# A change to a kernel

A Trainium2 kernel in raw Bass for eight cores. Each change is traced through the code before it is run; then its result is given, and at the end why.

## The inputs

From the reference program:

~~~python
kernel_name = 'mk_xattn_ffn_d2_seqx_r8_8f30dc'
~~~

The reference program's inputs, by name, type and shape, before any split over the cores:

~~~text
x: float32 [8, 128, 512]
ctx_4096: float32 [8, 128, 512]
mask_Bx1x4096_ff1: float32 [8, 1, 512]
mask_1x1xSxS2_ff0: float32 [1, 1, 128, 128]
L0_xattn_Wq: float32 [64, 128]
L0_xattn_bq: float32 [64]
L0_xattn_Wk: float32 [64, 128]
L0_xattn_bk: float32 [64]
L0_xattn_Wv: float32 [64, 128]
L0_xattn_bv: float32 [64]
L0_xattn_Wo: float32 [128, 64]
L0_xattn_bo: float32 [128]
L0_ffn_w_gate: float32 [1376, 512]
L0_ffn_w_up: float32 [1376, 512]
L0_ffn_w_down: float32 [512, 1376]
L1_xattn_Wq: float32 [4096, 512]
L1_xattn_Wk: float32 [1024, 512]
L1_xattn_Wv: float32 [1024, 512]
L1_xattn_Wo: float32 [512, 4096]
L1_xattn_q_norm_w: float32 [128]
L1_xattn_k_norm_w: float32 [128]
L1_ffn_w12: float32 [1024, 512]
L1_ffn_b12: float32 [1024]
L1_ffn_w3: float32 [512, 512]
L1_ffn_b3: float32 [512]
~~~

## The kernel

This version passes the check below. Parts that the changes do not touch are left out, as marked.

~~~python
from contextlib import ExitStack
import concourse.bass as bass
from concourse import mybir
F32 = mybir.dt.float32
FR = mybir.dt.float32r
ACT = mybir.ActivationFunctionType
ALU = mybir.AluOpType
AX_X = mybir.AxisListType.X
CORES = 8
P = 128
D = 512
KC = D // P
EPS = 1e-5
H0, DH0 = 8, 8
E0 = H0 * DH0
STACK = 32
NPATCH = D // P
MASKED = -1e30
LARGEST = 3e38
KVH, GROUP, HD = 8, 4, 128
INTER = 1376
NBLK = -(-INTER // D)
LASTW = INTER - (NBLK - 1) * D
STREAM = (["k0", "k1", "g0", "u0", "g1", "u1", "d0", "g2", "u2", "d1", "d2", "v0", "q0", "q1", "q2", "q3", "v1"]
          + [n for g in range(4, KVH) for n in (f"q{g}", f"o{g - 4}")]
          + [f"o{g}" for g in range(KVH - 4, KVH)] + ["G", "U", "D"])
AT = {name: i for i, name in enumerate(STREAM)}
WHOLE = ("k0", "k1", "v0", "v1")
WIDTH = {"g2": LASTW, "u2": LASTW}
PARTS = {"d2": -(-LASTW // P)}
STAGES, SPLITS = 10, 4
UNSPLIT = WHOLE + ("g0", "u0", "q0", "q1", "D")
FULL_OUT = (2, 3)
SPLIT = [n for n in STREAM if n not in UNSPLIT]
SPLIT_AT = {name: i for i, name in enumerate(SPLIT)}
SPLIT_PARTS = {name: (2, KC) if name == "G" else
               (0, 2) if name[0] == "o" and int(name[1]) not in FULL_OUT else
               (0, PARTS.get(name, KC)) for name in SPLIT}
UNITS = [(name, a, min(a + 2, SPLIT_PARTS[name][1])) for name in SPLIT for a in range(*SPLIT_PARTS[name], 2)]
def is_split(name, p):
    first, end = SPLIT_PARTS.get(name, (0, 0))
    return first <= p < end
def done_count(name, part=None):
    return max(i + 1 for i, (n, a, b) in enumerate(UNITS) if n == name and (part is None or a <= part < b))
def used(name):
    return AT[name] + 1
def turned_parts(n):
    return n + 1 + (n >= NBLK - 1)
DOWN = ["d0", "d1", "d2"]
GATE = ["g0", "g1", "g2"]
UP = ["u0", "u1", "u2"]
HALF = D // 2
BIAS_STEPS = (3, 4, 5)
STEPS = KVH + 3
MADE_TO = (("q3", 0), ("q4", 2), ("q5", 2), ("q6", 2), ("q7", 2), ("o4", 0), ("o5", 0), ("o6", 0), ("o7", 0), ("U", 0),
           ("U", 2))
def whole_outs(g):
    return sum(n not in FULL_OUT for n in range(g + 1))
def units_ahead(s):
    return done_count(*MADE_TO[s]) - (done_count(*MADE_TO[s - 1]) if s else done_count("q2"))
FILL = 13
def wait(eng, sem, value):
    if value > 0:
        eng.wait_ge(sem, value)
def build(nc, A, out):
    with ExitStack() as ctx:
        def alloc(stack):
            return lambda name, shape, dt=F32: stack.enter_context(nc.sbuf_tensor(name, shape, dt))
        ps = ctx.enter_context(nc.psum_tensor("ps", [P, 8, 512], F32))
        g_ = alloc(ctx)
        with nc.sbuf_tensor("stage", [P, STAGES, KC, D], F32) as stage:
            pass
        w_lo = g_("w_lo", [P, STAGES, KC, D], FR)
        w_hi = g_("w_hi", [P, SPLITS, KC, D], FR)
        x = g_("x", [P, D])
        xn = g_("xn", [P, D])
        hT = g_("hT", [P, KC, P])
        hT_hi = g_("hT_hi", [P, KC, P], FR)
        hT_lo = g_("hT_lo", [P, KC, P], FR)
        ctxT = g_("ctxT", [P, KC, P])
        ident = g_("ident", [P, P])
        neghalf = g_("neghalf", [P, KVH])
        stats = g_("stats", [P, 2, 6])
        sums = g_("sums", [P, 4])
# ... lines 85 to 98 left out
        ones = g_("ones", [1, P])
        ones_r = g_("ones_r", [1, P], FR)
        with ExitStack() as l0:
            a_ = alloc(l0)
# ... lines 103 to 120 left out
            o_raw = a_("o_raw", [P, 2, 4, P])
            rden0 = a_("rden0", [P, 2, 4 * GROUP])
            o_tile = a_("o_tile", [P, NPATCH, E0])
            gel = a_("gel", [P, 2, P])
# ... lines 125 to 129 left out
        with ExitStack() as l1:
# ... lines 131 to 134 left out
            with nc.sbuf_tensor("bias_in", [1, 3 * D], F32) as bias_in:
                pass
            bias_lo = a_("bias_lo", [1, 3 * D], FR)
            bias_hi = a_("bias_hi", [1, 3 * D], FR)
            silu = a_("silu", [P, 2, D])
            gated = a_("gated", [P, 2, D])
            gT = a_("gT", [P, KC, P])
            gT_hi = a_("gT_hi", [P, 2, KC, P], FR)
            gT_lo = a_("gT_lo", [P, 2, KC, P], FR)
            q_sq = a_("q_sq", [P, GROUP, HD])
            q_norm = a_("q_norm", [P, 2, GROUP, HD])
            qT = a_("qT", [P, 2, GROUP, P])
            qsum = a_("qsum", [P, GROUP])
            qvar = a_("qvar", [P, GROUP])
            rq = a_("rq", [P, GROUP])
            prob = a_("prob", [P, 2, GROUP, P])
            negmax = a_("negmax", [P, 2, GROUP])
            den = a_("den", [P, 2, GROUP])
            rden = a_("rden", [P, 2, GROUP])
            pT = a_("pT", [P, 2, GROUP, P])
            oT = a_("oT", [P, 2, 2, P])
            oT_hi = a_("oT_hi", [P, 2, GROUP, P], FR)
            oT_lo = a_("oT_lo", [P, 2, GROUP, P], FR)
        names = """x_in wst_in early_in ctxT_in ctx_in value_in late_in att_in out_written
            ident_zero ident_ready const_ready zeros_ready
            chunk_used
            stats_ready half_mean_ready squares_ready centered_ready mean_ready var_ready ln_rstd xn_ready ln_turned hT_ready hT_hi_ready hT_lo_ready hi_ready lo_ready q_eps_ready
            sel_zero sel_built sel_ready ones_built key_ready lo_bias_ready mask_step_ready
            mask_ready factor_ready neg_hi_ready k_stack_done q_stack_done k_stack_ready q_stack_ready q_max_ready
            v0_done v0_ready vaug_zero vaug_ready neg_zero s0_done max0_ready max_turned st0_done exp0_ready pv0_done
            o_raw_ready o_raw_turned rden0_ready o0_ready oT0_done gelu_ready wo0_done out_masked_ready half0_ready x_ready
            k_copied v_copied ksq_ready ksum_ready kvar_ready krstd_ready knorm_ready kT_done kT_copied
            silu_ready gated_ready g_turned gT_ready gT_hi_ready gT_lo_ready
            sq_ready qsum_ready qvar_ready rq_ready qnorm_ready q_turned qT_ready
            s_done masked_ready exp_ready rden_ready pn_ready p_turned pT_ready
            pv_done oT_ready oT_hi_ready oT_lo_ready oT_rest_ready
            bias_hi_ready bias_lo_ready neg_mask_ready""".split()
        S = {n: ctx.enter_context(nc.semaphore(n)) for n in names}
        k0_in = [ctx.enter_context(nc.semaphore(f"k0_in{p}")) for p in range(KC)]
        w_in = [ctx.enter_context(nc.semaphore(f"w_in{i}")) for i in range(STAGES)]
        K0_BANK, Q0_BANK, V0_BANK = 4, 6, 3
        S_BANKS = 0, 2, 4, 2
        MAX_BANKS = 0, 2
        ST_BANKS = 0, 4, 2, 0
        PV0_BANKS, TURN0_BANKS = (4, 2), (5, 3)
        KV_BANKS = 7, 6, 2, 6
        LN_BANKS = 4, 5
        GT_BANK, DOWN_BANK = 6, 7
        KT_BANKS = 4, 5
        Q_BANKS = 0, 1, 7
        G1T_BANKS = 6, 4
        QT_BANK, S_BANK, PT_BANK, OT_BANK, WO_BANK = 2, 3, 4, 5, 6
        def pair_cols(q):
            return slice(2 * P * q, 2 * P * (q + 1))
        def tiles(bank):
            return ps[:, bank:bank + 2, :].rearrange("p a (s n) -> p a s n", n=P)
        def heads(bank, n=GROUP):
            return ps[:, bank].rearrange("p (h d) -> p h d", h=n)
        def slot_of(name):
            return AT[name] % STAGES
        def chunk_in(eng, name):
            eng.wait_ge(w_in[slot_of(name)], 16 * (AT[name] // STAGES + (slot_of(name) > 0)))
        block = ctx.enter_context(nc.Block())
        @block.sync
        def _(sp):
            sp.dma_start(x[:], A["x"]).then_inc(S["x_in"], 16)
            sp.dma_start(wst[:], A["wst"]).then_inc(S["wst_in"], 16)
            sp.dma_start(ctx_nat[:], A["ctx"]).then_inc(S["ctx_in"], 16)
            sp.dma_start(wv0[:], A["wv0"]).then_inc(S["ctx_in"], 16)
            sp.dma_start(ctxT[:], A["ctxT"]).then_inc(S["ctxT_in"], 16)
            for p in range(KC):
                sp.dma_start(stage[:, 0, p], A["weights"][0, :, p]).then_inc(k0_in[p], 16)
            sp.dma_start(mask_b[:], A["mask"].partition_broadcast(P)).then_inc(S["late_in"], 16)
            sp.dma_start(wo0[:], A["wo0"]).then_inc(S["late_in"], 16)
            sp.dma_start(bo_col[:], A["bo0"]).then_inc(S["late_in"], 16)
            sp.dma_start(norm_w[:, 0:2], A["norm_w"]).then_inc(S["late_in"], 16)
            def chunk_load(c):
                name = STREAM[c]
                if c >= STAGES:
                    sp.wait_ge(S["chunk_used"], c - STAGES + 1)
                n, w = PARTS.get(name, KC), WIDTH.get(name, D)
                sp.dma_start(stage[:, slot_of(name), 0:n, :w], A["weights"][c, :, 0:n, :w])\
                  .then_inc(w_in[slot_of(name)], 16)
            for c in range(1, STAGES):
                chunk_load(c)
            for c in range(STAGES, len(STREAM)):
                if STREAM[c] == "q0":
                    sp.wait_ge(S["half0_ready"], 2)
                    sp.dma_start(mask1[:], A["mask1"]).then_inc(S["att_in"], 16)
# ... lines 224 to 229 left out
        def _(pool):
            V = nc.gpsimd
# ... lines 232 to 238 left out
            V.memset(neg_pad[:], 0.0).then_inc(S["neg_zero"], 1)
            pool.wait_ge(S["sel_zero"], 1)
            V.affine_select(out=sel_f32[:].rearrange("p (h c) -> p h c", c=STACK),
                            in_=sel_f32[:].rearrange("p (h c) -> p h c", c=STACK),
                            compare_op=ALU.not_equal, fill=1.0, base=-3 * DH0,
                            pattern=[[0, 4], [1, STACK]], channel_multiplier=-1).then_inc(S["sel_built"], 1)
            pool.wait_ge(S["ident_zero"], 1)
            V.affine_select(out=ident[:], in_=ident[:], compare_op=ALU.not_equal, fill=1.0, base=0,
                            pattern=[[-1, P]], channel_multiplier=1).then_inc(S["ident_ready"], 1)
            def ln_power(i):
                pool.wait_ge(S["var_ready"], i + 1)
                V.tensor_tensor(rstd[:], vareps[:], neghalf[:, 0:1], ALU.pow).then_inc(S["ln_rstd"], 1)
            pool.wait_ge(S["const_ready"], 2)
            pool.wait_ge(S["vaug_zero"], 1)
            V.memset(v_aug[:, :, :, DH0:DH0 + 1], 1.0).then_inc(S["vaug_ready"], 1)
            ln_power(0)
            ln_power(1)
            pool.wait_ge(S["k_copied"], 2)
            V.tensor_tensor(k_norm[:], k_raw[:], k_raw[:], ALU.mult).then_inc(S["ksq_ready"], 1)
            pool.wait_ge(S["kvar_ready"], 1)
            V.tensor_tensor(krstd[:], kvar[:], neghalf[:], ALU.pow).then_inc(S["krstd_ready"], 1)
            pool.wait_ge(S["krstd_ready"], 1)
            V.tensor_tensor(k_norm[:], k_raw[:], krstd[:].unsqueeze(2).broadcast_to([P, KVH, HD]), ALU.mult)\
             .then_inc(S["knorm_ready"], 1)
            for s in range(STEPS):
                if s < KVH:
                    pool.wait_ge(S["qvar_ready"], s + 1)
                    V.tensor_tensor(rq[:], qvar[:], neghalf[:, 0:GROUP], ALU.pow).then_inc(S["rq_ready"], 1)
                if 1 <= s <= KVH:
                    g = s - 1
                    pool.wait_ge(S["rden_ready"], g + 1)
                    V.tensor_tensor(prob[:, g % 2], prob[:, g % 2],
                                    rden[:, g % 2].unsqueeze(2).broadcast_to([P, GROUP, P]), ALU.mult)\
                     .then_inc(S["pn_ready"], 1)
                if s in BIAS_STEPS:
                    i = BIAS_STEPS.index(s)
                    cols = slice(i * D, (i + 1) * D)
                    pool.wait_ge(S["bias_hi_ready"], i + 1)
                    V.tensor_tensor(bias_lo[:, cols], bias_in[:, cols], bias_hi[:, cols].bitcast(F32), ALU.subtract)\
                     .then_inc(S["bias_lo_ready"], 1)
            ln_power(3)
        @block.scalar
        def _(act):
            def copy(o, i):
                return nc.scalar.activation(o, i, ACT.Copy)
            high_units = iter(UNITS)
            def hi(n):
                for _ in range(n):
                    name, a, b = next(high_units)
                    chunk_in(act, name)
                    if SPLIT_AT[name] >= SPLITS:
                        act.wait_ge(S["chunk_used"], used(SPLIT[SPLIT_AT[name] - SPLITS]))
                    s, w = SPLIT_AT[name] % SPLITS, WIDTH.get(name, D)
                    copy(w_hi[:, s, a:b, :w], stage[:, slot_of(name), a:b, :w]).then_inc(S["hi_ready"], 1)
            act.dma_start(mask_row[:], A["mask"]).then_inc(S["early_in"], 16)
            act.dma_start(stack_col[:], A["stack_col"]).then_inc(S["early_in"], 16)
            act.dma_start(bv0[:], A["bv0"].partition_broadcast(P)).then_inc(S["value_in"], 16)
            act.wait_ge(S["sel_built"], 1)
# ... lines 297 to 299 left out
            def stack_high(q, m):
                bank, sel = ((K0_BANK, 5), (Q0_BANK, 4))[m]
                act.wait_ge(S[("k_stack_done", "q_stack_done")[m]], q + 1)
                for g in range(2):
                    nc.scalar.activation(neg_hi[:, q, m, g], ps[:, bank + q * (m == 0), g * 2 * P:(g + 1) * 2 * P],
                                         ACT.Identity, bias=lo_bias[:, m, g:g + 1], scale=stack_col[:, sel:sel + 1])\
                      .then_inc(S["neg_hi_ready"], 1)
            def kv_copy(i):
                act.wait_ge(S["chunk_used"], used(WHOLE[i]))
                dst = (k_raw, v)[i // 2][:, 4 * (i % 2):4 * (i % 2) + 4]
                copy(dst, heads(KV_BANKS[i])).then_inc(S[("k_copied", "v_copied")[i // 2]], 1)
            def exp0(u):
                act.wait_ge(S["st0_done"], u + 1)
                nc.scalar.activation(pT0[:, u], tiles(ST_BANKS[u]), ACT.Exp, scale=float(DH0) ** -0.5)\
                  .then_inc(S["exp0_ready"], 1)
            def gelu0(q):
                act.wait_ge(S["oT0_done"], q + 1)
                nc.scalar.activation(gel[:, q], ps[:, PV0_BANKS[q], 0:P], ACT.Gelu).then_inc(S["gelu_ready"], 1)
# ... lines 318 to 327 left out
            def ln_evac(i):
                for half in range(2):
                    act.wait_ge(S["ln_turned"], 2 * i - 1 + half)
                    copy(hT[:, 2 * half:2 * half + 2], heads(LN_BANKS[half])[:, 0:2]).then_inc(S["hT_ready"], 1)
                act.wait_ge(S["hT_ready"], 2 * i)
                copy(hT_hi[:], hT[:]).then_inc(S["hT_hi_ready"], 1)
            def gate(n, bank, w=D):
                act.wait_ge(S["chunk_used"], used(GATE[n]))
                act.wait_ge(S["ln_rstd"], 2)
                wait(act, S["gated_ready"], n - 1)
                nc.scalar.activation(silu[:, n % 2, :w], ps[:, bank, :w], ACT.Silu, scale=rstd[:]).then_inc(S["silu_ready"], 1)
            def gated_evac(n, parts=KC, rows=P):
                act.wait_ge(S["g_turned"], n + 1)
                if n >= 2:
                    act.wait_ge(S["chunk_used"], used(DOWN[n - 2]))
                m = parts if rows == P else parts - 1
                last = copy(gT_hi[:, n % 2, 0:m], heads(GT_BANK)[:, 0:m])
                if rows < P:
                    last.then_inc(S["gT_hi_ready"], 1)
                    last = copy(gT_hi[:rows, n % 2, m], heads(GT_BANK)[:rows, m])
                last.then_inc(S["gT_hi_ready"], 1)
# ... lines 349 to 366 left out
            def squares(g):
                act.wait_ge(S["chunk_used"], used(f"q{g}"))
                wait(act, S["qsum_ready"], g)
                nc.scalar.activation(q_sq[:], heads(Q_BANKS[g % 3]), ACT.Square).then_inc(S["sq_ready"], 1)
            def turned_q(g):
                act.wait_ge(S["q_turned"], g + 1)
                wait(act, S["s_done"], g - 1)
                copy(qT[:, g % 2], heads(QT_BANK)).then_inc(S["qT_ready"], 1)
            def exponentials(g):
                act.wait_ge(S["masked_ready"], g + 1)
                for h in range(GROUP):
                    e = nc.scalar.activation(prob[:, g % 2, h], prob[:, g % 2, h], ACT.Exp,
                                             bias=negmax[:, g % 2, h:h + 1], scale=-1.0, accum_out=den[:, g % 2, h:h + 1])
                e.then_inc(S["exp_ready"], 1)
            def out_copies(g):
                act.wait_ge(S["pv_done"], g + 1)
                if g >= 2:
                    act.wait_ge(S["chunk_used"], used(f"o{g - 2}"))
                if g in FULL_OUT:
                    copy(oT_hi[:, g % 2], heads(OT_BANK)).then_inc(S["oT_hi_ready"], 1)
                else:
                    copy(oT[:, g % 2], heads(OT_BANK)[:, 2:4]).then_inc(S["oT_ready"], 1)
                    copy(oT_hi[:, g % 2, 0:2], heads(OT_BANK)[:, 0:2]).then_inc(S["oT_hi_ready"], 1)
            def bias_high(i):
                cols = slice(i * D, (i + 1) * D)
                act.wait_ge(S["att_in"], 32)
                copy(bias_hi[:, cols], bias_in[:, cols]).then_inc(S["bias_hi_ready"], 1)
                if i == 2:
                    copy(ones_r[:], ones[:]).then_inc(S["bias_hi_ready"], 1)
            nc.scalar.activation(exp_seen[:], ones[:, 0:1], ACT.Exp)
            squares(0)
# ... lines 398 to 419 left out
            ln_evac(3)
            act.wait_ge(S["chunk_used"], used("G"))
            nc.scalar.activation(silu[:, 0], ps[:, 0], ACT.Silu).then_inc(S["silu_ready"], 1)
            for j in range(2):
                act.wait_ge(S["g_turned"], NBLK + j + 1)
                copy(gT[:, 2 * j:2 * j + 2], heads(G1T_BANKS[j])[:, 0:2]).then_inc(S["gT_ready"], 1)
        @block.vector
        def _(dve):
            V = nc.vector
            low_units = iter(UNITS)
            def lo(n):
                for _ in range(n):
                    name, a, b = next(low_units)
                    dve.wait_ge(S["hi_ready"], done_count(name, b - 1))
                    at, s, w = slot_of(name), SPLIT_AT[name] % SPLITS, WIDTH.get(name, D)
                    V.tensor_tensor(w_lo[:, at, a:b, :w], stage[:, at, a:b, :w], w_hi[:, s, a:b, :w].bitcast(F32),
                                    ALU.subtract).then_inc(S["lo_ready"], 1)
            def ln_low(i):
                dve.wait_ge(S["hT_hi_ready"], i)
                V.tensor_tensor(hT_lo[:], hT[:], hT_hi[:].bitcast(F32), ALU.subtract).then_inc(S["hT_lo_ready"], 1)
            def gated_low(n, parts=KC, rows=P):
                dve.wait_ge(S["gT_hi_ready"], turned_parts(n))
                m = parts if rows == P else parts - 1
                last = V.tensor_tensor(gT_lo[:, n % 2, 0:m], heads(GT_BANK)[:, 0:m],
                                       gT_hi[:, n % 2, 0:m].bitcast(F32), ALU.subtract)
                if rows < P:
                    last.then_inc(S["gT_lo_ready"], 1)
                    last = V.tensor_tensor(gT_lo[:rows, n % 2, m], heads(GT_BANK)[:rows, m],
                                           gT_hi[:rows, n % 2, m].bitcast(F32), ALU.subtract)
                last.then_inc(S["gT_lo_ready"], 1)
            def add_and_sum(into, other, at):
                return V.tensor_tensor_reduce(out=into, in0=other, in1=into, scale=1.0, scalar=0.0, op0=ALU.add,
                                              op1=ALU.add, accum_out=sums[:, at:at + 1])
            def stats_of():
                V.bn_stats(stats[:, 0], x[:]).then_inc(S["stats_ready"], 1)
            def mean_of(i):
                dve.wait_ge(S["stats_ready"], 1 if i == 0 else 2)
                V.bn_aggr(meanvar[:], stats[:, 0:1]).then_inc(S["mean_ready"], 1)
                dve.wait_ge(S["mean_ready"], i + 1)
            def variance(i):
                V.tensor_scalar(vareps[:], meanvar[:, 1:2], EPS, None, ALU.add).then_inc(S["var_ready"], 1)
            def normalize(i, parts=1):
                dve.wait_ge(S["ln_rstd"], 1 if i == 0 else 3)
                n = D // parts
                for h in range(parts):
                    V.tensor_scalar(xn[:, h * n:(h + 1) * n], x[:, h * n:(h + 1) * n], meanvar[:, 0:1], rstd[:],
                                    ALU.subtract, ALU.mult).then_inc(S["xn_ready"], 1)
            def center(i):
                dve.wait_ge(S["mean_ready"], i + 1)
                for half in range(2):
                    cols = slice(half * HALF, (half + 1) * HALF)
                    V.tensor_scalar(xn[:, cols], x[:, cols], meanvar[:, 0:1], None, ALU.subtract).then_inc(S["xn_ready"], 1)
                dve.wait_ge(S["xn_ready"], 2 * i + 2)
                V.bn_stats(stats[:, 1], xn[:]).then_inc(S["squares_ready"], 1)
# ... lines 474 to 477 left out
                if i == 2:
                    dve.wait_ge(S["var_ready"], i + 1)
                    V.tensor_scalar(q_eps[:], vareps[:], EPS, None, ALU.mult).then_inc(S["q_eps_ready"], 1)
            dve.wait_ge(S["x_in"], 16)
            stats_of()
# ... lines 483 to 485 left out
            dve.wait_ge(S["early_in"], 32)
            V.tensor_scalar(mask_step[:], mask_row[:], 0.0, -MASKED, ALU.is_gt, ALU.mult).then_inc(S["mask_step_ready"], 1)
            for m, sel in ((0, 5), (1, 4)):
                V.tensor_scalar(lo_bias[:, m], stack_col[:, m:4:2], stack_col[:, sel:sel + 1], None, ALU.mult)\
# ... lines 490 to 493 left out
            def stack_rest(q, m):
                bank, dst = ((K0_BANK + q, k_stack), (Q0_BANK, q_stack))[m]
                dve.wait_ge(S["neg_hi_ready"], 4 * q + 2 * m + 2)
                for g in range(2):
                    V.scalar_tensor_tensor(dst[:, g, pair_cols(q)], ps[:, bank, g * 2 * P:(g + 1) * 2 * P],
                                           stack_col[:, 2 * g + m:2 * g + m + 1], neg_hi[:, q, m, g].bitcast(F32),
                                           ALU.add, ALU.add).then_inc(S[("k_stack_ready", "q_stack_ready")[m]], 1)
            def max0(u):
                q, half = divmod(u, 2)
                dve.wait_ge(S["s0_done"], u + 1)
                V.tensor_reduce(neg_pad[:, q].rearrange("p s (h c) -> p h s c", c=STACK)
                                [:, 2 * half:2 * half + 2, :, 3 * DH0 + 1],
                                tiles(S_BANKS[u]), AX_X, ALU.max, negate=True).then_inc(S["max0_ready"], 1)
            def q_max(q):
                dve.wait_ge(S["max_turned"], q + 1)
                stack = q_stack[:, :, pair_cols(q)].rearrange("p g (s n) -> p s g n", n=P)
                V.tensor_tensor(stack, ps[:, MAX_BANKS[q]].rearrange("p (s g n) -> p s g n", s=2, g=2),
                                stack.bitcast(F32), ALU.add)\
                 .then_inc(S["q_max_ready"], 1)
            def o_evac(q):
                dve.wait_ge(S["pv0_done"], q + 1)
                V.tensor_copy(o_raw[:, q], heads(PV0_BANKS[q])).then_inc(S["o_raw_ready"], 1)
            def out0(q):
                dve.wait_ge(S["o_raw_turned"], q + 1)
                o = ps[:, TURN0_BANKS[q]].rearrange("p (h c) -> p h c", c=STACK)
                V.reciprocal(rden0[:, q].unsqueeze(2), o[:, :, DH0:DH0 + 1]).then_inc(S["rden0_ready"], 1)
                dve.wait_ge(S["rden0_ready"], q + 1)
                V.tensor_tensor(o_tile[:, 2 * q:2 * q + 2].rearrange("p s (h e) -> p (s h) e", e=DH0), o[:, :, 0:DH0],
                                rden0[:, q].unsqueeze(2).broadcast_to([P, 4 * GROUP, DH0]), ALU.mult)\
                 .then_inc(S["o0_ready"], 1)
            def add0(q):
                dve.wait_ge(S["wo0_done"], q + 1)
                V.scalar_tensor_tensor(out_masked[:, q], ps[:, TURN0_BANKS[q], 0:2 * P], bo_col[:], mask_b[:, pair_cols(q)],
                                       ALU.add, ALU.mult).then_inc(S["out_masked_ready"], 1)
                dve.wait_ge(S["out_masked_ready"], q + 1)
                add_and_sum(x[:, pair_cols(q)], out_masked[:, q], q).then_inc(S["half0_ready"], 1)
                dve.wait_ge(S["half0_ready"], q + 1)
                if q == 0:
                    V.tensor_scalar(half_mean[:], sums[:, 0:1], 1.0 / D, None, ALU.mult).then_inc(S["half_mean_ready"], 1)
                else:
                    dve.wait_ge(S["half_mean_ready"], 1)
# ... lines 535 to 555 left out
            V.tensor_scalar(norm_w[:, 2:3], norm_w[:, 0:1], norm_w[:, 1:2], -float(HD) ** -0.5,
                            ALU.mult, ALU.mult).then_inc(S["factor_ready"], 1)
            o_evac(0)
            o_evac(1)
# ... lines 560 to 562 left out
            add0(1)
            def gate_up(n, bank, w=D):
                dve.wait_ge(S["silu_ready"], n + 1)
                dve.wait_ge(S["chunk_used"], used(UP[n]))
                wait(dve, S["g_turned"], n - 1)
                V.scalar_tensor_tensor(gated[:, n % 2, :w], ps[:, bank, :w], rstd[:], silu[:, n % 2, :w],
                                       ALU.mult, ALU.mult)\
                 .then_inc(S["gated_ready"], 1)
            def add_to_x(bank, last):
                dve.wait_ge(S["chunk_used"], used(last))
                V.tensor_tensor(x[:], x[:], ps[:, bank], ALU.add).then_inc(S["x_ready"], 1)
            center(1)
            ln_low(1)
            lo(4)
            gate_up(0, 1)
            lo(2)
            gated_low(0)
            dve.wait_ge(S["ksq_ready"], 1)
            V.tensor_reduce(ksum[:], k_norm[:], AX_X, ALU.add).then_inc(S["ksum_ready"], 1)
            dve.wait_ge(S["ksum_ready"], 1)
            V.tensor_scalar(kvar[:], ksum[:], 1.0 / HD, EPS, ALU.mult, ALU.add).then_inc(S["kvar_ready"], 1)
            lo(2)
            gate_up(1, 3)
            lo(2)
            gated_low(1)
            lo(2)
            gate_up(2, 1, LASTW)
            lo(2)
            gated_low(2, PARTS["d2"], LASTW % P)
            dve.wait_ge(S["chunk_used"], used("d2"))
            add_and_sum(x[:], ps[:, DOWN_BANK], 2).then_inc(S["x_ready"], 1)
            dve.wait_ge(S["x_ready"], 1)
            V.tensor_scalar(meanvar[:, 0:1], sums[:, 2:3], 1.0 / D, None, ALU.mult).then_inc(S["mean_ready"], 1)
            center(2)
            ln_low(2)
            lo(2)
            def variances(g):
                dve.wait_ge(S["sq_ready"], g + 1)
                V.tensor_reduce(qsum[:], q_sq[:], AX_X, ALU.add).then_inc(S["qsum_ready"], 1)
                dve.wait_ge(S["qsum_ready"], g + 1)
                wait(dve, S["rq_ready"], g)
                V.tensor_scalar(qvar[:], qsum[:], 1.0 / HD, q_eps[:], ALU.mult, ALU.add).then_inc(S["qvar_ready"], 1)
            def q_normalize(g):
                dve.wait_ge(S["rq_ready"], g + 1)
                wait(dve, S["q_turned"], g - 1)
                V.tensor_tensor(q_norm[:, g % 2], heads(Q_BANKS[g % 3]), rq[:].unsqueeze(2).broadcast_to([P, GROUP, HD]),
                                ALU.mult).then_inc(S["qnorm_ready"], 1)
            def mask_scores(g):
                dve.wait_ge(S["s_done"], g + 1)
                wait(dve, S["p_turned"], g - 1)
                for h in range(GROUP):
                    last = V.tensor_tensor_reduce(out=prob[:, g % 2, h], in0=heads(S_BANK)[:, h], in1=neg_mask[:],
                                                  scale=1.0, scalar=LARGEST, op0=ALU.add, op1=ALU.min,
                                                  accum_out=negmax[:, g % 2, h:h + 1])
                last.then_inc(S["masked_ready"], 1)
            def reciprocals(g):
                dve.wait_ge(S["exp_ready"], g + 1)
                V.reciprocal(rden[:, g % 2], den[:, g % 2]).then_inc(S["rden_ready"], 1)
            def turned_prob(g):
                dve.wait_ge(S["p_turned"], g + 1)
                wait(dve, S["pv_done"], g - 1)
                V.tensor_copy(pT[:, g % 2], heads(PT_BANK)).then_inc(S["pT_ready"], 1)
            def out_low(g):
                dve.wait_ge(S["oT_hi_ready"], g + 1)
                if g not in FULL_OUT:
                    dve.wait_ge(S["oT_ready"], whole_outs(g))
                if g >= 2:
                    dve.wait_ge(S["chunk_used"], used(f"o{g - 2}"))
                if g in FULL_OUT:
                    V.tensor_tensor(oT_lo[:, g % 2, 2:4], heads(OT_BANK)[:, 2:4], oT_hi[:, g % 2, 2:4].bitcast(F32),
                                    ALU.subtract).then_inc(S["oT_rest_ready"], 1)
                V.tensor_tensor(oT_lo[:, g % 2, 0:2], heads(OT_BANK)[:, 0:2], oT_hi[:, g % 2, 0:2].bitcast(F32),
                                ALU.subtract).then_inc(S["oT_lo_ready"], 1)
            dve.wait_ge(S["att_in"], 32)
            V.tensor_scalar(neg_mask[:], mask1[:], -1.0, None, ALU.mult).then_inc(S["neg_mask_ready"], 1)
            dve.wait_ge(S["neg_mask_ready"], 1)
            dve.wait_ge(S["q_eps_ready"], 1)
            variances(0)
            lo(1)
            q_normalize(0)
            variances(1)
            lo(1)
            q_normalize(1)
            mask_scores(0)
            lo(units_ahead(1) - 1)
            reciprocals(0)
            for s in range(2, STEPS):
                n = units_ahead(s)
                if s >= 3:
                    out_low(s - 3)
                if s < KVH:
                    variances(s)
                if s <= KVH:
                    mask_scores(s - 1)
                between = n // 2 if s >= KVH - 1 else n // 3
                lo(between)
                if s < KVH:
                    q_normalize(s)
                if s <= KVH + 1:
                    turned_prob(s - 2)
                if s <= KVH:
                    reciprocals(s - 1)
                lo(n - between)
            add_to_x(WO_BANK, f"o{KVH - 1}")
            dve.wait_ge(S["x_ready"], 2)
            stats_of()
            mean_of(3)
            variance(3)
            normalize(3, 2)
            ln_low(3)
            dve.wait_ge(S["silu_ready"], NBLK + 1)
            dve.wait_ge(S["chunk_used"], used("U"))
            for j in range(2):
                half = slice(j * HALF, (j + 1) * HALF)
                V.tensor_tensor(gated[:, j, :HALF], ps[:, 1, half], silu[:, 0, half], ALU.mult)\
                 .then_inc(S["gated_ready"], 1)
            add_to_x(DOWN_BANK, "D")
        @block.tensor
        def _(pe):
            T = nc.tensor
            def part(name, p, o, src, start, stop, cols=None, done=None):
                w, rows = WIDTH.get(name, D), src[0].shape[0]
                cols = cols or slice(0, w)
                if is_split(name, p):
                    s_hi, s_lo = src
                    pe.wait_ge(S["hi_ready"], done_count(name, p))
                    pe.wait_ge(S["lo_ready"], done_count(name, p))
                    m_hi = w_hi[:rows, SPLIT_AT[name] % SPLITS, p, cols]
                    T.matmul(o, s_hi, m_hi, start=start, stop=False)
                    T.matmul(o, s_lo, m_hi, start=False, stop=False)
                    last = T.matmul(o, s_hi, w_lo[:rows, slot_of(name), p, cols], start=False, stop=stop)
                else:
                    chunk_in(pe, name)
                    last = T.matmul(o, src[0], stage[:rows, slot_of(name), p, cols], start=start, stop=stop)
                if p == PARTS.get(name, KC) - 1 if done is None else done:
                    last.then_inc(S["chunk_used"], 1)
                return last
            def kv(name, p):
                i = WHOLE.index(name)
                if i == 0:
                    pe.wait_ge(S["ctxT_in"], 16)
                    pe.wait_ge(k0_in[p], 16)
                elif p == 0:
# ... lines 706 to 708 left out
                    elif i == 2:
                        pe.wait_ge(S["gated_ready"], 2)
                    else:
                        pe.wait_ge(S["gT_lo_ready"], turned_parts(2))
                last = T.matmul(ps[:, KV_BANKS[i]], ctxT[:, p], stage[:, slot_of(name), p], start=p == 0, stop=p == KC - 1)
                if p == KC - 1:
                    last.then_inc(S["chunk_used"], 1)
            def turn(bank, src, n=KC, w=P):
                for k in range(n):
                    last = T.transpose(heads(bank)[:, k], src(k), ident[:])
                return last
            pe.wait_ge(S["zeros_ready"], 1)
            def fill(bank, n):
                for _ in range(n):
                    T.matmul(ps[:, bank], zeros[:, 0:P], zeros[:], start=True, stop=True)
            fill(0, FILL)
            def values():
                pe.wait_ge(S["ctx_in"], 32)
                for n in range(NPATCH):
                    last = T.matmul(ps[:, V0_BANK, n * E0:(n + 1) * E0], ctx_nat[:, n * P:(n + 1) * P], wv0[:],
                                    start=True, stop=True)
                last.then_inc(S["v0_done"], 1)
            def group(g):
                return slice(g * 2 * P, (g + 1) * 2 * P)
            def k_stacks(q):
                pe.wait_ge(S["wst_in"], 16)
                pe.wait_ge(S["xn_ready"], q + 1)
                for g in range(2):
                    T.matmul(ps[:, K0_BANK + q, group(g)], wst[:, 2 * g], xn[:, pair_cols(q)], start=g == 0, stop=False)
                pe.wait_ge(S["sel_ready"], 1)
                pe.wait_ge(S["mask_ready"], 1)
                for g in range(2):
                    last = T.matmul(ps[:, K0_BANK + q, group(g)], sel_rows[:], key_rows[:, pair_cols(q)],
                                    start=False, stop=g == 1)
                last.then_inc(S["k_stack_done"], 1)
            def q_stacks(q):
                wait(pe, S["q_stack_ready"], 2 * q)
                for g in range(2):
                    last = T.matmul(ps[:, Q0_BANK, group(g)], wst[:, 2 * g + 1], xn[:, pair_cols(q)],
                                    start=g == 0, stop=g == 1)
                last.then_inc(S["q_stack_done"], 1)
            def score_tiles(bank, u, turned):
                q, half = divmod(u, 2)
                for s in range(4):
                    patch, grp = 2 * q + s // 2, s % 2
                    for a in range(2):
                        h = 2 * half + a
                        rows = slice(STACK * h, STACK * h + STACK)
                        cols = slice(patch * P, patch * P + P)
                        qs, ks = q_stack[rows, grp, cols], k_stack[rows, grp, cols]
                        last = T.matmul(tiles(bank)[:, a, s], ks if turned else qs, qs if turned else ks,
                                        start=True, stop=True)
                return last
            def scores(u):
                q = u // 2
                pe.wait_ge(S["k_stack_ready"], 2 * q + 2)
                pe.wait_ge(S["q_stack_ready"], 2 * q + 2)
                if u == 1:
                    pe.wait_ge(S["v0_ready"], 1)
                if u == 3:
                    pe.wait_ge(S["max0_ready"], 2)
                score_tiles(S_BANKS[u], u, False).then_inc(S["s0_done"], 1)
            def turn_max(q):
                pe.wait_ge(S["ident_ready"], 1)
                pe.wait_ge(S["max0_ready"], 2 * q + 2)
                for s in range(4):
                    last = T.transpose(heads(MAX_BANKS[q])[:, s], neg_pad[:, q, s], ident[:])
                last.then_inc(S["max_turned"], 1)
            def scores_turned(u):
                pe.wait_ge(S["q_max_ready"], u // 2 + 1)
                if u == 1:
                    pe.wait_ge(S["max0_ready"], 3)
                if u == 3:
                    pe.wait_ge(S["exp0_ready"], 1)
                score_tiles(ST_BANKS[u], u, True).then_inc(S["st0_done"], 1)
            def times_v0(q):
                pe.wait_ge(S["exp0_ready"], 2 * q + 2)
                for s in range(4):
                    for h in range(4):
                        half, a = divmod(h, 2)
                        last = T.matmul(heads(PV0_BANKS[q])[STACK * h:STACK * h + STACK, s],
                                        v_aug[:, 2 * q + s // 2, 4 * (s % 2) + h], pT0[:, 2 * q + half, a, s],
                                        start=True, stop=True)
                last.then_inc(S["pv0_done"], 1)
            def turn_raw(q):
                pe.wait_ge(S["o_raw_ready"], q + 1)
                turn(TURN0_BANKS[q], lambda s: o_raw[:, q, s]).then_inc(S["o_raw_turned"], 1)
            def turn_o0(q):
                pe.wait_ge(S["o0_ready"], q + 1)
                T.transpose(ps[:, PV0_BANKS[q], 0:P], o_tile[:, 2 * q:2 * q + 2].rearrange("p a e -> p (a e)"), ident[:])\
                 .then_inc(S["oT0_done"], 1)
            def out_patches(q):
                pe.wait_ge(S["late_in"], 16 * 4)
                pe.wait_ge(S["gelu_ready"], q + 1)
                for a in range(2):
                    last = T.matmul(ps[:, TURN0_BANKS[q], a * P:(a + 1) * P], wo0[:, a], gel[:, q],
                                    start=True, stop=True)
                last.then_inc(S["wo0_done"], 1)
# ... lines 807 to 836 left out
            kv("k1", 3)
            def ln_turn(i):
                for half in range(2):
                    pe.wait_ge(S["xn_ready"], 2 * i + 1 + half)
                    turn(LN_BANKS[half], lambda k: xn[:, (2 * half + k) * P:(2 * half + k + 1) * P], 2)\
                        .then_inc(S["ln_turned"], 1)
            def ln_wait(i, k):
                pe.wait_ge(S["hT_ready"], 2 * i - 1 + k // 2)
            def token_rows(name, k):
                i = 1 if name in GATE + UP else 2 if name[0] == "q" else 3
                if not is_split(name, k):
                    ln_wait(i, k)
                    return (hT[:, k],)
                pe.wait_ge(S["hT_hi_ready"], i)
                pe.wait_ge(S["hT_lo_ready"], i)
                return hT_hi[:, k], hT_lo[:, k]
            def project(name, bank, parts=range(KC), start=True):
                w = WIDTH.get(name, D)
                for k in parts:
                    part(name, k, ps[:, bank, :w], token_rows(name, k), start and k == 0, k == KC - 1)
            def turn_gated(n, w=D):
                pe.wait_ge(S["gated_ready"], n + 1)
                if n:
                    pe.wait_ge(S["gT_lo_ready"], turned_parts(n - 1))
                for k in range(-(-w // P)):
                    cols = min(P, w - k * P)
                    last = T.transpose(heads(GT_BANK)[:cols, k], gated[:, n % 2, k * P:k * P + cols], ident[:])
                last.then_inc(S["g_turned"], 1)
            def down(n, start, stop, w=D):
                pe.wait_ge(S["gT_lo_ready"], turned_parts(n))
                parts = -(-w // P)
                for k in range(parts):
                    rows = min(P, w - k * P)
                    part(DOWN[n], k, ps[:, DOWN_BANK], (gT_hi[:rows, n % 2, k], gT_lo[:rows, n % 2, k]),
                         start and k == 0, stop and k == parts - 1)
# ... lines 872 to 893 left out
            kv("v0", 3)
            def q_parts(g, parts):
                if g < KVH:
                    project(f"q{g}", Q_BANKS[g % 3], parts)
            def turn_q(g):
                pe.wait_ge(S["qnorm_ready"], g + 1)
                wait(pe, S["qT_ready"], g)
                turn(QT_BANK, lambda h: q_norm[:, g % 2, h]).then_inc(S["q_turned"], 1)
            def group_scores(g):
                pe.wait_ge(S["qT_ready"], g + 1)
                wait(pe, S["masked_ready"], g)
                for h in range(GROUP):
                    last = T.matmul(heads(S_BANK)[:, h], qT[:, g % 2, h], kT[:, g], start=True, stop=True)
                last.then_inc(S["s_done"], 1)
            def turn_prob(g):
                pe.wait_ge(S["pn_ready"], g + 1)
                wait(pe, S["pT_ready"], g)
                turn(PT_BANK, lambda h: prob[:, g % 2, h]).then_inc(S["p_turned"], 1)
            def times_v(g):
                if g == 0:
                    pe.wait_ge(S["v_copied"], 2)
                pe.wait_ge(S["pT_ready"], g + 1)
                wait(pe, S["oT_lo_ready"], g)
                T.matmul(ps[:, OT_BANK], v[:, g], pT[:, g % 2].rearrange("p h n -> p (h n)"), start=True, stop=True)\
                 .then_inc(S["pv_done"], 1)
            def output(g, parts):
                for h in parts:
                    if h < 2:
                        pe.wait_ge(S["oT_lo_ready"], g + 1)
                    elif g in FULL_OUT:
                        pe.wait_ge(S["oT_rest_ready"], FULL_OUT.index(g) + 1)
                    else:
                        pe.wait_ge(S["oT_ready"], whole_outs(g))
                    src = (oT_hi[:, g % 2, h], oT_lo[:, g % 2, h]) if is_split(f"o{g}", h) else (oT[:, g % 2, h - 2],)
                    part(f"o{g}", h, ps[:, WO_BANK], src, g == 0 and h == 2, g == KVH - 1 and h == 1, done=h == 1)
            q_parts(0, range(KC))
            q_parts(1, range(KC))
# ... lines 931 to 936 left out
            for s in range(2, STEPS):
# ... lines 938 to 940 left out
                    group_scores(s - 1)
                if s != 3:
                    q_parts(s + 1, range(2, KC))
                if s == 2:
                    kv("v1", 1)
                    kv("v1", 2)
                    kv("v1", 3)
                    q_parts(4, range(2))
                if s == KVH + 1:
                    turn_prob(s - 2)
                if s >= 3:
                    output(s - 3, range(2, GROUP))
                if s <= KVH:
                    turn_prob(s - 2)
                if s == 2:
                    q_parts(4, range(2, KC))
                if s >= 3:
                    output(s - 3, range(2))
                if s < KVH:
                    turn_q(s)
                if s <= KVH + 1:
                    times_v(s - 2)
            pe.wait_ge(S["bias_hi_ready"], 4)
            pe.wait_ge(S["bias_lo_ready"], 3)
            for i, bank in enumerate((0, 1, DOWN_BANK)):
                cols = slice(i * D, (i + 1) * D)
                T.matmul(ps[:, bank], ones_r[:], bias_hi[:, cols], start=True, stop=False)
                T.matmul(ps[:, bank], ones_r[:], bias_lo[:, cols], start=False, stop=False)
            ln_turn(3)
            project("G", 0, start=False)
            project("U", 1, start=False)
            for j in range(2):
                pe.wait_ge(S["gated_ready"], NBLK + j + 1)
                for k in range(2):
                    last = T.transpose(heads(G1T_BANKS[j])[:, k], gated[:, j, k * P:(k + 1) * P], ident[:])
                last.then_inc(S["g_turned"], 1)
            for k in range(KC):
                pe.wait_ge(S["gT_ready"], k // 2 + 1)
                part("D", k, ps[:, DOWN_BANK], (gT[:, k],), False, k == KC - 1)
def kernel(**inputs):
    import numpy as np
    import concourse.bacc as _bacc
    from concourse.bass_utils import run_bass_kernel_spmd as _run
    a = {k: np.asarray(v) for k, v in inputs.items()}
    def stack(w, group, parts):
        o = np.zeros((P,) + w.shape[1:], w.dtype)
        for h in range(4):
            for r in range(parts):
                at = STACK * h + DH0 * r
                o[at:at + DH0] = w[(4 * group + h) * DH0:(4 * group + h + 1) * DH0]
        return o
    wst = np.zeros((P, 4, P), np.float32)
    stack_col = np.zeros((P, 6), np.float32)
    mask_sel = np.zeros((1, P), np.float32)
    for grp in range(2):
        wst[:, 2 * grp] = stack(a["L0_xattn_Wk"], grp, 3).T
        wst[:, 2 * grp + 1] = stack(a["L0_xattn_Wq"], grp, 3).T
        stack_col[:, 2 * grp] = stack(a["L0_xattn_bk"], grp, 3)
        stack_col[:, 2 * grp + 1] = stack(a["L0_xattn_bq"], grp, 3)
        stack_col[3 * DH0::STACK, 2 * grp + 1] = 1.0
    for h in range(4):
        stack_col[STACK * h + DH0:STACK * h + 2 * DH0, 4] = -1.0
        stack_col[STACK * h + 2 * DH0:STACK * h + 3 * DH0, 5] = -1.0
    mask_sel[0, 3 * DH0::STACK] = 1.0
# ... lines 1005 to 1008 left out
    def put(name, w, row, col):
        block = w.T[row:row + D, col:col + D]
        for k in range(-(-block.shape[0] // P)):
            b = block[k * P:(k + 1) * P]
            weights[AT[name], :b.shape[0], k, :b.shape[1]] = b
# ... lines 1014 to 1051 left out
    A = {n[3:]: nc.dram_tensor(n, v.shape, mybir.dt.from_np(v.dtype), kind="ExternalInput").ap()
         for n, v in feeds[0].items()}
    out = nc.dram_tensor("out_0", (P, D), F32, kind="ExternalOutput").ap()
# ... lines 1055 to 1058 left out
~~~

## The check

Each version is built for the chip and then run in the instruction-level simulator with its race detector on. The run must end, and the outputs must be finite and agree with the reference within bounds. A version can fail by a data race, a semaphore race, a deadlock, NaN or inf, wrong values, a read of memory that it has not written, or a refusal by the build. The simulator fills memory that was never written with NaN and refuses most reads of bytes that still belong to an earlier tile.

## Change 1, to the kernel above

~~~diff
--- before.py
+++ after.py
@@ -29,7 +29,7 @@
 WIDTH = {"g2": LASTW, "u2": LASTW}
 PARTS = {"d2": -(-LASTW // P)}
 STAGES, SPLITS = 10, 4
-UNSPLIT = WHOLE + ("g0", "u0", "q0", "q1", "D")
+UNSPLIT = WHOLE + ("g0", "u0", "q0", "D")
 FULL_OUT = (2, 3)
 SPLIT = [n for n in STREAM if n not in UNSPLIT]
 SPLIT_AT = {name: i for i, name in enumerate(SPLIT)}
@@ -52,12 +52,12 @@
 HALF = D // 2
 BIAS_STEPS = (3, 4, 5)
 STEPS = KVH + 3
-MADE_TO = (("q3", 0), ("q4", 2), ("q5", 2), ("q6", 2), ("q7", 2), ("o4", 0), ("o5", 0), ("o6", 0), ("o7", 0), ("U", 0),
+MADE_TO = (("q2", 2), ("q4", 2), ("q5", 2), ("q6", 2), ("q7", 2), ("o4", 0), ("o5", 0), ("o6", 0), ("o7", 0), ("U", 0),
            ("U", 2))
 def whole_outs(g):
     return sum(n not in FULL_OUT for n in range(g + 1))
 def units_ahead(s):
-    return done_count(*MADE_TO[s]) - (done_count(*MADE_TO[s - 1]) if s else done_count("q2"))
+    return done_count(*MADE_TO[s]) - (done_count(*MADE_TO[s - 1]) if s else done_count("q1"))
 FILL = 13
 def wait(eng, sem, value):
     if value > 0:
@@ -168,7 +168,7 @@
             sq_ready qsum_ready qvar_ready rq_ready qnorm_ready q_turned qT_ready
             s_done masked_ready exp_ready rden_ready pn_ready p_turned pT_ready
             pv_done oT_ready oT_hi_ready oT_lo_ready oT_rest_ready
-            bias_hi_ready bias_lo_ready neg_mask_ready""".split()
+            bias_hi_ready bias_lo_ready up_half_done neg_mask_ready""".split()
         S = {n: ctx.enter_context(nc.semaphore(n)) for n in names}
         k0_in = [ctx.enter_context(nc.semaphore(f"k0_in{p}")) for p in range(KC)]
         w_in = [ctx.enter_context(nc.semaphore(f"w_in{i}")) for i in range(STAGES)]
@@ -183,6 +183,7 @@
         KT_BANKS = 4, 5
         Q_BANKS = 0, 1, 7
         G1T_BANKS = 6, 4
+        UP_BANKS = 1, 2
         QT_BANK, S_BANK, PT_BANK, OT_BANK, WO_BANK = 2, 3, 4, 5, 6
         def pair_cols(q):
             return slice(2 * P * q, 2 * P * (q + 1))
@@ -264,12 +265,6 @@
                 if s < KVH:
                     pool.wait_ge(S["qvar_ready"], s + 1)
                     V.tensor_tensor(rq[:], qvar[:], neghalf[:, 0:GROUP], ALU.pow).then_inc(S["rq_ready"], 1)
-                if 1 <= s <= KVH:
-                    g = s - 1
-                    pool.wait_ge(S["rden_ready"], g + 1)
-                    V.tensor_tensor(prob[:, g % 2], prob[:, g % 2],
-                                    rden[:, g % 2].unsqueeze(2).broadcast_to([P, GROUP, P]), ALU.mult)\
-                     .then_inc(S["pn_ready"], 1)
                 if s in BIAS_STEPS:
                     i = BIAS_STEPS.index(s)
                     cols = slice(i * D, (i + 1) * D)
@@ -618,6 +613,9 @@
             def reciprocals(g):
                 dve.wait_ge(S["exp_ready"], g + 1)
                 V.reciprocal(rden[:, g % 2], den[:, g % 2]).then_inc(S["rden_ready"], 1)
+                dve.wait_ge(S["rden_ready"], g + 1)
+                V.tensor_tensor(prob[:, g % 2], prob[:, g % 2], rden[:, g % 2].unsqueeze(2).broadcast_to([P, GROUP, P]),
+                                ALU.mult).then_inc(S["pn_ready"], 1)
             def turned_prob(g):
                 dve.wait_ge(S["p_turned"], g + 1)
                 wait(dve, S["pv_done"], g - 1)
@@ -671,10 +669,13 @@
             normalize(3, 2)
             ln_low(3)
             dve.wait_ge(S["silu_ready"], NBLK + 1)
-            dve.wait_ge(S["chunk_used"], used("U"))
             for j in range(2):
                 half = slice(j * HALF, (j + 1) * HALF)
-                V.tensor_tensor(gated[:, j, :HALF], ps[:, 1, half], silu[:, 0, half], ALU.mult)\
+                if j == 0:
+                    dve.wait_ge(S["up_half_done"], 1)
+                else:
+                    dve.wait_ge(S["chunk_used"], used("U"))
+                V.tensor_tensor(gated[:, j, :HALF], ps[:, UP_BANKS[j], :HALF], silu[:, 0, half], ALU.mult)\
                  .then_inc(S["gated_ready"], 1)
             add_to_x(DOWN_BANK, "D")
         @block.tensor
@@ -962,21 +963,32 @@
                     times_v(s - 2)
             pe.wait_ge(S["bias_hi_ready"], 4)
             pe.wait_ge(S["bias_lo_ready"], 3)
-            for i, bank in enumerate((0, 1, DOWN_BANK)):
-                cols = slice(i * D, (i + 1) * D)
-                T.matmul(ps[:, bank], ones_r[:], bias_hi[:, cols], start=True, stop=False)
-                T.matmul(ps[:, bank], ones_r[:], bias_lo[:, cols], start=False, stop=False)
-            ln_turn(3)
-            project("G", 0, start=False)
-            project("U", 1, start=False)
-            for j in range(2):
+            for bank, first, w in ((0, 0, D), (UP_BANKS[0], D, HALF), (UP_BANKS[1], D + HALF, HALF), (DOWN_BANK, 2 * D, D)):
+                T.matmul(ps[:, bank, :w], ones_r[:], bias_hi[:, first:first + w], start=True, stop=False)
+                T.matmul(ps[:, bank, :w], ones_r[:], bias_lo[:, first:first + w], start=False, stop=False)
+            def up_half(j, parts):
+                for k in parts:
+                    last = part("U", k, ps[:, UP_BANKS[j], :HALF], token_rows("U", k), False, k == KC - 1,
+                                cols=slice(j * HALF, (j + 1) * HALF), done=j == 1 and k == KC - 1)
+                return last
+            def turn_half(j):
                 pe.wait_ge(S["gated_ready"], NBLK + j + 1)
                 for k in range(2):
                     last = T.transpose(heads(G1T_BANKS[j])[:, k], gated[:, j, k * P:(k + 1) * P], ident[:])
                 last.then_inc(S["g_turned"], 1)
-            for k in range(KC):
+            def down_part(k):
                 pe.wait_ge(S["gT_ready"], k // 2 + 1)
                 part("D", k, ps[:, DOWN_BANK], (gT[:, k],), False, k == KC - 1)
+            ln_turn(3)
+            project("G", 0, start=False)
+            up_half(0, range(KC)).then_inc(S["up_half_done"], 1)
+            up_half(1, range(3))
+            turn_half(0)
+            up_half(1, range(3, KC))
+            down_part(0)
+            turn_half(1)
+            for k in range(1, KC):
+                down_part(k)
 def kernel(**inputs):
     import numpy as np
     import concourse.bacc as _bacc
~~~

### Trace

1. The hunks in order.
   - `UNSPLIT` loses `q1`, so `q1` gets hi/lo halves in `w_hi`/`w_lo`.
   - `MADE_TO[0]` becomes `("q2", 2)` and the base of `units_ahead` becomes `done_count("q1")`.
   - A semaphore `up_half_done` and `UP_BANKS = 1, 2` are added.
   - Pool loses the `prob *= rden` multiply. Vector gains it inside `reciprocals`, with the increment of `pn_ready`.
   - The final Vector loop reads `ps[:, UP_BANKS[j], :HALF]` and waits on `up_half_done`, then on `chunk_used`.
   - The PE tail seeds four bias regions, runs U in column halves in banks 1 and 2, and interleaves the transposes with D.

2. The unit list after the change. `LASTW` = 1376 - 1024 = 352 and `PARTS["d2"]` = 3. Numbering units from 1:
   - g1 1-2, u1 3-4, d0 5-6, g2 7-8, u2 9-10, d1 11-12, d2 13-14.
   - q1 15-16, q2 17-18, q3 19-20, q4 21-22, o0 23, q5 24-25, o1 26, q6 27-28.
   - o2 29-30 and o3 33-34 (both in `FULL_OUT`), q7 31-32, o4 to o7 35-38, G 39, U 40-41.

   There are 41 units. Before the change q1 was absent, every later number was 2 lower, and the total was 39.

3. Do the Vector `lo` calls before the attention loop still match? Printed calls: `lo(4)`, then `lo(2)` after `gate_up(0, 1)`, `lo(2)`, `lo(2)`, `lo(2)`, `lo(2)`, and `lo(2)` after `ln_low(2)`. That is 4 + 6·2 = 16. The new base `done_count("q1")` is 16 and the old base `done_count("q2")` was also 16, so this part agrees.

4. Does the stretch for steps 0 and 1 agree as well? The unchanged lines are `variances(0)`, `lo(1)`, `q_normalize(0)`, `variances(1)`, `lo(1)`, `q_normalize(1)`, `mask_scores(0)`, `lo(units_ahead(1) - 1)`.
   - Before: `units_ahead(0)` = done(q3,0) - 16 = 17 - 16 = 1, and `units_ahead(1)` = done(q4,2) - 17 = 20 - 17 = 3. The calls make 1 + 1 + 2 = 4, reaching unit 20, as the table asks.
   - After: `units_ahead(0)` = done(q2,2) - 16 = 18 - 16 = 2, and `units_ahead(1)` = 22 - 18 = 4. The calls make 1 + 1 + 3 = 5, reaching unit 21. The table asks for 22.

   The first `lo(1)` is a constant that stood for `units_ahead(0)` = 1, and that value is now 2. Vector leaves step 1 one unit short.

5. Is the missing unit made up later? In `for s in range(2, STEPS)` each trip makes `between` + `n - between` = `n = units_ahead(s)`. Over s = 2 to 10 the sum telescopes to done(U,2) - done(q4,2) = 41 - 22 = 19. First trip: s = 2 gives done(q5,2) - 22 = 25 - 22 = 3, reaching 24. Last trip: s = 10 gives 41 - 40 = 1. The total is 16 + 5 + 19 = 40. After the loop come `add_to_x`, `stats_of`, `ln_low(3)` and the gated multiply, with no further `lo`. So `lo_ready` ends at 40.

6. Could a left-out Vector line call `lo`? Before the change the printed calls sum to 16 + 4 + (39 - 20) = 39, all units of that version. One more call would exhaust `low_units`, and the diff touches no left-out line. The printed calls are therefore all of them, and 40 stands.

7. Who waits for the 41st? `SPLIT_PARTS["U"]` is (0, 4), so `part("U", 2, ...)` takes the split branch and runs `pe.wait_ge(S["lo_ready"], done_count("U", 2))`, that is, 41. In `up_half(0, range(KC))` parts 0 and 1 need 40, and part 2 needs 41. Nothing else increments `lo_ready`, so PE stops there. Vector then waits on `up_half_done` >= 1, whose increment sits on the last matmul of that same half. Neither moves again.

8. Does the lag break an earlier step? At PE's s = 2, `q_parts(4, range(2))` needs 21, which step 1 supplies. `q_parts(4, range(2, KC))` needs 22, the `lo(1)` of Vector's `between` at s = 2. Before it Vector waits for `s_done` 2 and the squares of q2, both from earlier PE work. PE's `turn_prob(0)` comes ahead of those q4 parts, so Vector is not kept waiting on them. An earlier stall at some later step would be the same kind of failure. The scalar engine's `hi` calls are partly left out and are not guessed at; even with all 41 high units made, `lo_ready` stays at 40.

9. The moved multiply. `reciprocals` waits `exp_ready` >= g+1 before reading `den`, and `rden_ready` >= g+1 before the product, so the same-engine read-after-write on `rden` has the semaphore the Trainium skill's VectorE page demands. `prob` was written by the scalar engine's exponentials, covered by `exp_ready`, whose increment is on the last of the in-order activations. PE's `turn_prob` still waits `pn_ready`, incremented once per group. The removed Pool wait took only its own instruction with it. Pool's overwrite of `rq` is still held by `qvar_ready`, which Vector raises after the previous `q_normalize` in its strict FIFO. That place closes.

10. The U halves. Each bias seed opens its own bank with `start=True`: banks 0, 1, 2 and 7. The Trainium skill's PSUM page says such a matmul clears the written bits of its whole bank, and no two groups share a bank here. Bank 2 last held the transposed q of group 7, copied out by the scalar engine; PE's `group_scores(7)` waited for `qT_ready` 8 before reaching the tail. Bank 1's last reader is `q_normalize(7)`, since 7 % 3 = 1, and `turn_q(7)` waited for it. `done=False` for half 0 is not None, so `chunk_used` rises once for U, on half 1's last part. Vector reads bank 1 while PE writes bank 2, which are different banks. Nothing fails here.

11. Split `q1`. `token_rows` waits `hT_hi_ready` and `hT_lo_ready` at 2 before handing over the halves, and `SPLIT_AT["q1"]` = 7 gives `w_hi` slot 3, guarded by the general rule in `hi`. Its low units 15-16 are the `lo(2)` after `ln_low(2)`. Sound.

12. Weighing: the moved multiply and the U split hold up on the printed lines. The fixed `lo(1)` against `units_ahead(0)` = 2 leaves `lo_ready` at 40, while PE needs 41 for U part 2, on every schedule. The forecast is a hang in the tail: PE on `lo_ready`, Vector on `up_half_done`.

Verdict before the run: it deadlocks (chance of passing: 3 in 100).

### Result

The version deadlocked.

~~~text
DeadlockException: Deadlock detected!
simulate(): machine quiescent with 16 timeline(s) still parked — deadlock:
  Core 0: PE is stuck at I-1957 (Matmult, kernel.py:692): lo_ready (Sem127) is 40 and must be >= 41. Everything found on this core that adds to it has run; DVE I-900 (TensorTensor, kernel.py:430) is the last in program order.
  Core 0: PL is stuck at I-2027 (EventSemaphore, just after kernel.py:251): barrier_Pool_Activation_PE_DVE_SP_gather (Sem96) is 0 and must be >= 4. ACT I-2018 (Drain, just after kernel.py:278) would add 1, bu
~~~

## Trying a fix

Steps 4 to 7 of the trace found this: `lo_ready` at 40 is Vector's whole supply, and 41 is PE's need for U part 2. The Pool line is only the end barrier. The last `lo` call before the loop must also supply the excess of `units_ahead(0)`.

~~~diff
--- before.py
+++ after.py
@@ -643,5 +643,5 @@
             q_normalize(1)
             mask_scores(0)
-            lo(units_ahead(1) - 1)
+            lo(units_ahead(0) + units_ahead(1) - 2)
             reciprocals(0)
             for s in range(2, STEPS):
~~~

The three calls now make 1 + 1 + 4 = 6 units, reaching 22, and the loop's 19 end at 41. Unit 22 needs its high half before `reciprocals(0)`; the scalar calls are left out, but likely make it in time, as they made unit 20 before the change. The calls before `q_normalize(0)` and `q_normalize(1)` keep counts that already ran. The tail after U part 2 runs for the first time, and its waits look closed. Chance of passing: 88 in 100.

The patched version passed the check.

The run confirms that 41 low units let Vector and PE finish with agreeing outputs, in the simulator, not on a chip. The patch cures the fault, and the sum of the three calls now follows both table entries. Its last call puts four units, not three, between `mask_scores(0)` and `reciprocals(0)`; the first literal `lo(1)` is another place to mend. That the left-out `hi` calls keep up was a guess, and this run did not stall on them.

## Why change 1 failed

The rule comes from the code's own counts: the `lo` calls must together make at least as many units as the largest `done_count` that PE waits for. Before the change the literal `lo(1)` equalled `units_ahead(0)`, 17 - 16 = 1, so literals and table agreed. A chip would hang too: the Trainium skill's page on debugging hangs lists an unsatisfiable semaphore wait as a cause (not run).

The trace in hindsight. The forecast was right, and by the true cause. Step 4 decided it, by setting the literal against the table; steps 5 and 7 carried the shortfall to U part 2, where the run stopped. Step 8 left the Scalar `hi` calls open because they are partly left out; the result settles that no earlier wait stopped PE. Step 6's inference about left-out Vector lines is borne out by the count in the message. The patched version's pass bears out that the moved multiply and the U halves, steps 9 and 10, hid no second fault that the check finds.

To carry over. When a change adds units to a counted stream or edits the table that paces it, sum every producer call, literal ones included, and compare the total with the largest count that a consumer waits for.
